# A change to a kernel

A Trainium2 kernel in raw Bass for eight cores. Each change is traced through the code before it is run; then its result is given, and at the end why.

## The inputs

From the reference program:

~~~python
kernel_name = 'mk_seq_postln_d1_jaxref_1024_b865d0'
~~~

The reference program's inputs, by name, type and shape, before any split over the cores:

~~~text
L0_attn_hidden_states: float32 [8, 4096, 1024]
L0_attn_W_qkv: float32 [2048, 1024]
L0_attn_conv_w: float32 [2048, 1, 4]
L0_attn_W_z: float32 [1024, 1024]
L0_attn_W_b: float32 [16, 1024]
L0_attn_W_a: float32 [16, 1024]
L0_attn_dt_bias: float32 [16]
L0_attn_A_log: float32 [16]
L0_attn_norm_weight: float32 [64]
L0_attn_W_out: float32 [1024, 1024]
L0_ffn_w_gate: float32 [4096, 1024]
L0_ffn_w_up: float32 [4096, 1024]
L0_ffn_w_down: float32 [1024, 4096]
~~~

## The kernel

This version passes the check below. Parts that the changes do not touch are left out, as marked.

~~~python
import numpy as np
from contextlib import ExitStack
import concourse.bass as bass
import concourse.mybir as mybir
# ... lines 5 to 11 stand in the diff
D = 1024
NH = 16
NJ = 8
DK = 64
DV = 64
CONV = 2048
INNER = 4096
C = 128
# ... lines 20 to 25 stand in the diff
    NCH = NGR * CPG
    NTT = seq_len // 128
    nc = bass.Bass("TRN2", target_bir_lowering=False)
    x_d = nc.dram_tensor("x", [seq_len, D], F32, kind="ExternalInput").ap()
    wqkv_d = nc.dram_tensor("wqkv", [CONV, D], F32, kind="ExternalInput").ap()
    convw_d = nc.dram_tensor("convw", [CONV, 4], F32, kind="ExternalInput").ap()
    wz_d = nc.dram_tensor("wz", [D, D], F32, kind="ExternalInput").ap()
    wba_d = nc.dram_tensor("wba", [32, D], F32, kind="ExternalInput").ap()
# ... lines 34 to 36 left out
    wout_d = nc.dram_tensor("wout", [D, D], F32, kind="ExternalInput").ap()
    wg_d = nc.dram_tensor("wg", [INNER, D], F32, kind="ExternalInput").ap()
    wu_d = nc.dram_tensor("wu", [INNER, D], F32, kind="ExternalInput").ap()
    wd_d = nc.dram_tensor("wd", [D, INNER], F32, kind="ExternalInput").ap()
    out_d = nc.dram_tensor("out", [seq_len, D], F32, kind="ExternalOutput").ap()
    x1_d = nc.dram_tensor("x1s", [seq_len, D], F32, kind="Internal").ap()
    wdt_d = nc.dram_tensor("wdts", [INNER, D], BF16, kind="Internal").ap()
    bc_d = nc.dram_tensor("bcast", [1, 4096], F32, kind="Internal").ap()
    bc2_d = nc.dram_tensor("bcast2", [1, 64], F32, kind="Internal").ap()
    es = ExitStack()
    def sem(name):
        return es.enter_context(nc.semaphore(name))
    def sbt(name, shape, dt):
        return es.enter_context(nc.sbuf_tensor(name, shape, dt))
    def pst(name, shape, dt):
        return es.enter_context(nc.psum_tensor(name, shape, dt))
# ... lines 53 to 120 left out
    s_om = sem("out_mm")
    s_ov = sem("out_v")
    s_n1 = sem("v_ln_stat")
# ... lines 124 to 163 stand in the diff
    mask_incl = sbt("mask_incl", [128, 128], F32)
    mask_str = sbt("mask_str", [128, 128], F32)
# ... lines 166 to 168 left out
    onecol = sbt("onecol", [128, 1], F32)
    eps5c = sbt("eps5c", [128, 1], F32)
    eps6c = sbt("eps6c", [128, 1], F32)
    cstat = sbt("cstat", [128, 16], F32)
    pbig = pst("pbig", [128, 2048], F32)
    psolA = pst("psolA", [128, 512], F32)
    psolB = pst("psolB", [128, 512], F32)
    psolC = pst("psolC", [128, 512], F32)
    pmisc = pst("pmisc", [128, 512], F32)
    pbbf = pbig[:].bitcast(BF16)
    esA = ExitStack()
    def sA(name, shape, dt):
        return esA.enter_context(nc.sbuf_tensor(name, shape, dt))
# ... lines 182 to 230 left out
    x1t = otm
    esA.close()
# ... lines 233 to 256 stand in the diff
        return qkvs[p0:p0 + 64, oc * 528 + 16 + c0: oc * 528 + 16 + c1]
    def ksl(j, c0, c1):
        oc = 4 + j // 2
        p0 = (j % 2) * 64
        return qkvs[p0:p0 + 64, oc * 528 + 16 + c0: oc * 528 + 16 + c1]
# ... lines 262 to 270 left out
        return pw[:, (2 * i) * 128:(2 * i + 1) * 128]
    def pwo(i):
# ... lines 273 to 287 stand in the diff
        e.dma_start(out=nw_rep[:], in_=nw_d.partition_broadcast(128).squeeze(1)).then_inc(s_ld0, 16)
        n = 0
        for (O, dst, stride) in ((CONV, wqkvT, CONV), (32, wbaT, 32), (D, wzT, D), (D, woutT, D)):
            for r in range(max(1, O // 128)):
# ... lines 292 to 296 left out
                src, w = (stgba, 32) if O == 32 else (stg, 128)
                for ic in range(8):
                    e.dma_start(out=dst[:, ic * stride + r * 128: ic * stride + r * 128 + w],
                                in_=src[:, ic * 128:(ic + 1) * 128], transpose=True).then_inc(s_wt, 16)
            if O == 32:
                for oc in range(16):
                    e.dma_start(out=convw_sb[:, oc * 4:(oc + 1) * 4],
                                in_=convw_d[oc * 128:(oc + 1) * 128, :]).then_inc(s_cw, 16)
# ... lines 305 to 317 left out
    def sync_p1(e, ci):
# ... lines 319 to 323 left out
        e.dma_start(out=bc2_d[0:1, 0:16], in_=Gtm[127:128, :]).then_inc(s_bcW, 16)
        e.wait_ge(s_bcW, 48 * (ci + 1))
        e.wait_ge(s_lam8, ci)
        e.dma_start(out=GCrep[:], in_=bc2_d[0:1, 0:16].partition_broadcast(128).squeeze(1)).then_inc(s_bcG, 16)
    def sync_rep(e, ci, k):
        off = (k // 2) * 2048 + (k % 2) * 1024
        e.wait_ge(s_et, 4 * ci + k)
        e.dma_start(out=repG[:], in_=bc_d[0:1, off:off + 1024].partition_broadcast(128).squeeze(1)).then_inc(s_rg, 16)
# ... lines 332 to 345 left out
    def sync_hn(e, ci):
        tt = ci % CPG
        e.wait_ge(s_om, 2 * ci)
        e.wait_ge(s_og5, ci + 1)
        for ic in range(8):
# ... lines 351 to 353 left out
    def sync_x1(e, ci):
        e.wait_ge(s_n3, ci + 1)
        e.dma_start(out=x1_d[ci * 128:(ci + 1) * 128, :], in_=x1t[:]).then_inc(s_x1s, 16)
# ... lines 357 to 372 left out
                sync_hn(e, ci)
                sync_x1(e, ci)
# ... lines 375 to 410 stand in the diff
        e.affine_select(out=identB[:], in_=identB[:], compare_op=ALU.not_equal, fill=1.0, base=0,
                        pattern=[[-1, 128]], channel_multiplier=1).then_inc(s_gc, 1)
# ... lines 413 to 426 left out
        e.affine_select(out=mask_str[:], in_=mask_str[:], compare_op=ALU.is_gt, fill=NEG, base=0,
# ... lines 428 to 443 left out
    def pool_phase1(e):
        for g in range(NGR):
            t0 = g * GT
            e.wait_ge(s_hnf, 128 * CPG * g)
# ... lines 448 to 482 stand in the diff
            e.wait_ge(s_wt, 128 * 33)
            e.wait_ge(s_vset, 1)
        e.wait_ge(s_apv, 12 * 4 * g)
        for oc in range(16):
            ps = pbig[:, (oc % 4) * 512:((oc % 4) + 1) * 512]
            n = 32 * g + oc
            if n >= 4:
                e.wait_ge(s_qe, n - 3)
            for ic in range(8):
                r = e.matmul(ps, lhsT=wqkvT[:, ic * CONV + oc * 128: ic * CONV + (oc + 1) * 128],
                             rhs=xfm[:, ic * GT:(ic + 1) * GT], start=(ic == 0), stop=(ic == 7))
            r.then_inc(s_qm, 1)
        for oc in range(16):
            ps = pbig[:, (oc % 4) * 512:((oc % 4) + 1) * 512]
            n = 32 * g + 16 + oc
# ... lines 498 to 525 left out
    def pe_p0(e, ci):
# ... lines 527 to 531 left out
        e.transpose(pbig[0:16, 1664:1792], in_=glb[:, tt * 32 + 16:(tt + 1) * 32],
                    identity=identF[:]).then_inc(s_gT, 1)
# ... lines 534 to 579 left out
    def pe_wave(e, ci, w):
# ... lines 581 to 602 left out
        for i, h in enumerate(hs):
            slot = (h // 4) * 2 + (h % 2)
# ... lines 605 to 620 left out
    def pe_out(e, ci):
        e.wait_ge(s_hnf, 128 * (ci + 1))
        e.wait_ge(s_wo, 2 * ci + 2)
        for oc2 in range(2):
# ... lines 625 to 629 left out
            r.then_inc(s_om, 1)
    def pe_phase1(e):
        e.wait_ge(s_gc, 10)
        for g in range(NGR):
# ... lines 634 to 640 left out
            for tt in range(CPG):
# ... lines 642 to 651 left out
                if nx:
                    pe_solve(e, ci + 1, 0)
# ... lines 654 to 726 stand in the diff
        e.memset(eps6c[:], 1e-6)
        e.wait_ge(s_nega, 1)
        e.tensor_scalar(out=negexpA[:], in0=negexpA[:], scalar1=-1.0, scalar2=None,
                        op0=ALU.mult).then_inc(s_nega2, 1)
        e.wait_ge(s_cw, 256)
        e.wait_ge(s_gc, 10)
        for oc in range(16):
            for j in range(4):
                col = (oc * 4 + j) * 128
                e.tensor_scalar(out=diag[:, col:col + 128], in0=identB[:],
                                scalar1=convw_sb[:, oc * 4 + j:oc * 4 + j + 1], scalar2=None, op0=ALU.mult)
# ... lines 738 to 745 left out
    def v_group(e, g):
        for oc in range(16):
            e.wait_ge(s_qm, 32 * g + 16 + oc + 1)
            e.tensor_copy(out=qkvs[:, oc * 528 + 13: oc * 528 + 16],
                          in_=qkvs[:, oc * 528 + 16 + 509: oc * 528 + 16 + 512]).then_inc(s_halo, 1)
        for tt in range(4):
# ... lines 752 to 756 left out
            e.tensor_add(out=sp_t[:], in0=pmisc[:, 16:32], in1=dtb_rep[:]).then_inc(s_ba1, 1)
# ... lines 758 to 764 left out
            e.tensor_scalar(out=lcol, in0=lcol, scalar1=-1.0, scalar2=None, op0=ALU.mult).then_inc(s_ba5, 1)
    def v_p0(e, ci):
# ... lines 767 to 776 left out
        e.tensor_copy(out=Gtm[:], in_=pbig[0:128, 1792:1808]).then_inc(s_gtm, 1)
# ... lines 778 to 841 left out
    def v_wave(e, ci, w):
# ... lines 843 to 871 left out
        for i, h in enumerate(odd):
            slot = (h // 4) * 2 + (h % 2)
            r = e.tensor_copy(out=Sb2[:, slot * DV:(slot + 1) * DV], in_=pmisc[0:128, i * 64:(i + 1) * 64])
        r.then_inc(s_wsb2, 1)
    def v_gate(e, ci):
# ... lines 877 to 882 left out
        e.tensor_reduce(out=sp_t[:], in_=pscr[:].rearrange("p (h d) -> p h d", h=16),
                        axis=AX.X, op=ALU.add).then_inc(s_og3, 1)
# ... lines 885 to 903 left out
    def v_ln(e, ci):
# ... lines 905 to 919 left out
        e.tensor_scalar(out=x1t[:], in0=x1t[:], scalar1=cstat[:, 2:3], scalar2=cstat[:, 6:7],
                        op0=ALU.subtract, op1=ALU.mult).then_inc(s_n3, 1)
    def v_phase1(e):
        v_setup(e)
        for g in range(NGR):
# ... lines 925 to 935 left out
            for tt in range(CPG):
# ... lines 937 to 956 left out
                v_ln(e, ci)
                if nx:
# ... lines 959 to 1127 stand in the diff
        e.wait_ge(s_vset, 1)
        e.wait_ge(s_nega2, 1)
    def s_group(e, g):
        for oc in range(16):
            ps = pbig[:, (oc % 4) * 512:((oc % 4) + 1) * 512]
            e.wait_ge(s_qm, 32 * g + oc + 1)
            if oc == 0:
                e.wait_ge(s_wmm, 2 * 4 * g)
                e.wait_ge(s_ktv, 192 * 4 * g)
            e.activation(out=qkvs[:, oc * 528 + 16: oc * 528 + 16 + GT], in_=ps, func=AF.Identity).then_inc(s_qe, 1)
        for oc in range(16):
            ps = pbig[:, (oc % 4) * 512:((oc % 4) + 1) * 512]
            e.wait_ge(s_qm, 32 * g + 16 + oc + 1)
            e.wait_ge(s_halo, 16 * g + oc + 1)
            e.activation(out=qkvs[:, oc * 528 + 16: oc * 528 + 16 + GT], in_=ps, func=AF.Silu).then_inc(s_qe, 1)
        e.wait_ge(s_og, 4 * g)
        for tt in range(4):
            for zc in range(2):
                ps = psolA[:] if zc == 0 else psolB[:]
                e.wait_ge(s_zm, 8 * g + 2 * tt + zc + 1)
                e.activation(out=zs[:, tt * 1024 + zc * 512: tt * 1024 + (zc + 1) * 512], in_=ps,
                             func=AF.Silu).then_inc(s_ze, 1)
        for tt in range(4):
# ... lines 1151 to 1171 left out
            e.activation(out=sp_t2[:], in_=pmisc[:, 0:16], func=AF.Relu, scale=-1.0).then_inc(s_ba4, 1)
            e.wait_ge(s_ba5, n + 1)
            e.activation(out=btm[:, tt * 16:(tt + 1) * 16], in_=lcol, func=AF.Exp).then_inc(s_ba6, 1)
# ... lines 1175 to 1185 left out
    def s_eh(e, ci, k):
# ... lines 1187 to 1189 left out
        if k < 2:
            if ci >= 2:
                e.wait_ge(s_wu, 2 * (ci - 1))
            dst = par2(Einc, ci, 2048)
        else:
            e.wait_ge(s_sq, 12 * ci)
            dst = Ebs
        e.activation(out=dst[:, h0 * 128:(h0 + 8) * 128], in_=etmp[:], func=AF.Exp).then_inc(s_ex, 1)
    def s_p7(e, ci):
# ... lines 1199 to 1202 left out
        for h in range(NH):
            o = (h // 2) * 128 + (h % 2) * 64
            e.activation(out=xhead(ci, h)[:, 0:64], in_=vtm[:, o:o + 64], func=AF.Identity,
                         scale=btm[:, tt * 16 + h:tt * 16 + h + 1])
# ... lines 1207 to 1215 left out
    def s_wave(e, ci, w):
# ... lines 1217 to 1220 left out
        for i, h in enumerate(hs):
            r = e.activation(out=kbh[:, i * 64:(i + 1) * 64], in_=kslc(ci, h), func=AF.Identity,
                             scale=par2(EGc, ci, NH)[:, h:h + 1])
# ... lines 1224 to 1236 left out
    def s_gate(e, ci):
# ... lines 1238 to 1244 left out
        e.activation(out=sp_t2[:], in_=sp_t2[:], func=AF.Exp, scale=-0.5).then_inc(s_og4, 1)
    def s_ln(e, ci):
# ... lines 1247 to 1249 left out
        e.activation(out=cstat[:, 6:7], in_=cstat[:, 6:7], func=AF.Exp, scale=-0.5).then_inc(s_n2, 1)
    def s_phase1(e):
        s_setup(e)
        for g in range(NGR):
# ... lines 1254 to 1261 left out
            for tt in range(CPG):
# ... lines 1263 to 1276 left out
                    s_solve(e, ci + 1, 0)
                s_ln(e, ci)
# ... lines 1279 to 1312 stand in the diff
            def _(e):
                sync_phase1(e)
                sync_ffn_weights(e)
                sync_ffn(e)
            @blk.gpsimd
# ... lines 1318 to 1324 stand in the diff
                v_phase1(e)
                v_ffn_weights(e)
# ... lines 1327 to 1368 left out
~~~

## The check

Each version is built for the chip and then run in the instruction-level simulator with its race detector on. The run must end, and the outputs must be finite and agree with the reference within bounds. A version can fail by a data race, a semaphore race, a deadlock, NaN or inf, wrong values, a read of memory that it has not written, or a refusal by the build. The simulator fills memory that was never written with NaN and refuses most reads of bytes that still belong to an earlier tile.

## Change 1, to the kernel above

~~~diff
--- before.py
+++ after.py
@@ -5,7 +5,7 @@
 from concourse.bass_utils import run_bass_kernel_spmd
 F32 = mybir.dt.float32
 BF16 = mybir.dt.bfloat16
-I32 = mybir.dt.int32
+F8 = mybir.dt.float8e4
 AF = mybir.ActivationFunctionType
 ALU = mybir.AluOpType
 AX = mybir.AxisListType
@@ -20,6 +20,7 @@
 GT = 512
 LN8 = float(np.log(8.0))
 NEG = -1e30
+MAGIC = 12582912.0
 def build_nc(seq_len=4096):
     NGR = seq_len // GT
     CPG = GT // C
@@ -124,40 +125,37 @@
     s_n2 = sem("s_ln_rs")
     s_n3 = sem("v_ln_out")
     s_x1s = sem("x1_stored")
-    s_vB = sem("v_sgs0")
-    s_amq = [sem("am_ld0"), sem("am_ld1")]
+    s_amq = [sem("am_ld0"), sem("am_ld1"), sem("am_ld2")]
     s_ams = sem("am_abs")
-    s_amv = sem("am_acc")
+    s_amv = sem("am_rowsum")
     s_amt = sem("am_total_mm")
-    s_amc = sem("am_total_v")
-    s_amw = sem("am_total_st")
-    s_aml = sem("am_total_ld")
     s_srep = sem("v_srep")
-    s_twq = [sem("tw_ld0"), sem("tw_ld1")]
+    s_twq = [sem("tw_ld0"), sem("tw_ld1"), sem("tw_ld2")]
+    s_twa = sem("tw_low")
     s_tw = sem("tw_tern")
     s_twm = sem("tw_transposed")
     s_twc = sem("tw_copied")
-    s_tdq = sem("td_ld")
-    s_td = sem("td_tern")
-    s_tdm = sem("td_transposed")
-    s_tdc = sem("td_copied")
-    s_tds = sem("td_stored")
-    s_wd = [sem("wd_ld0"), sem("wd_ld1"), sem("wd_ld2")]
-    s_x1 = [sem("x1_ld0"), sem("x1_ld1")]
+    s_x1 = [sem("x1_ld0"), sem("x1_ld1"), sem("x1_ld2")]
+    s_xqy = sem("v_xq_scaled")
     s_xq = sem("v_xq")
     s_xqm = sem("xq_transposed")
-    s_xqf = sem("v_xqfm")
-    s_gu = sem("gu_mm")
+    s_xqf = sem("xq_copied")
+    s_g = sem("gate_mm")
+    s_u = sem("up_mm")
     s_sil = sem("s_silu")
     s_h = sem("v_h")
+    s_hmx = sem("v_hmax")
+    s_sc = sem("v_hscale")
+    s_ya = sem("s_hq_scaled")
     s_hq = sem("v_hq")
     s_hqm = sem("hq_transposed")
-    s_hqf = sem("v_hqfm")
+    s_hqf = sem("hq_copied")
     s_dn = sem("down_mm")
-    s_pv = sem("v_post")
-    s_ps = sem("s_post")
+    s_pr = sem("v_resid")
+    s_pv = sem("v_stats")
+    s_ps = sem("p_rstd")
     s_po = sem("v_out")
-    s_o = sem("out_stored")
+    s_o = [sem("out_stored0"), sem("out_stored1")]
     identB = sbt("identB", [128, 128], BF16)
     ishB = sbt("ishB", [128, 128], BF16)
     identF = sbt("identF", [128, 128], F32)
@@ -233,24 +231,36 @@
     esB = ExitStack()
     def sB(name, shape, dt):
         return esB.enter_context(nc.sbuf_tensor(name, shape, dt))
-    wgT = sB("wgT", [128, 8 * INNER], BF16)
-    wuT = sB("wuT", [128, 8 * INNER], BF16)
-    wdk = sB("wdk", [128, 3 * 2048], BF16)
-    tfh = sB("tfh", [128, 1024], F32)
-    x1g = sB("x1g", [128, 2 * 1024], F32)
+    wg8 = sB("wg8", [128, 8 * INNER], F8)
+    wu8 = sB("wu8", [128, 8 * INNER], F8)
+    wd8 = sB("wd8", [128, 32 * D], F8)
+    sgs = sB("sgs", [128, 32], F32)
+    srep = sB("srep", [128, 16], F32)
+    ones = sB("ones", [128, 128], F32)
+    mgc = sB("mgc", [128, 1], F32)
+    mhalf = sB("mhalf", [128, 1], F32)
+    esW = ExitStack()
+    def sW(name, shape, dt):
+        return esW.enter_context(nc.sbuf_tensor(name, shape, dt))
+    wst = [sW("wst%d" % i, [128, 4096], F32) for i in range(3)]
+    wlo = sW("wlo", [128, 4096], BF16)
+    wtn = [sW("wtn%d" % i, [128, 4096], BF16) for i in range(2)]
+    esW.close()
+    x1g = [sB("x1g%d" % i, [128, 1024], F32) for i in range(3)]
+    xqy = sB("xqy", [128, 1024], F32)
     xq = sB("xq", [128, 1024], BF16)
     xqfm = sB("xqfm", [128, 2 * 1024], BF16)
+    sil = sB("sil", [128, 2 * 512], F32)
     h2 = sB("h2", [128, 4096], F32)
-    hqfm = sB("hqfm", [128, 2 * 4096], BF16)
-    sgs = sB("sgs", [128, 8], F32)
-    srep = sB("srep", [128, 8], F32)
-    scl = sB("scl", [128, 24], F32)
-    ot2 = sB("ot2", [128, 1024], F32)
-    tscr = sB("tscr", [128, 4096], BF16)
-    hq = tscr
+    hmx = sB("hmx", [128, 8], F32)
+    hq = sB("hq", [128, 4096], BF16)
+    hqfm = sB("hqfm", [128, 4096], BF16)
+    xsc = sB("xsc", [128, 8], F32)
+    hsc = sB("hsc", [128, 8], F32)
+    ot = [sB("ot%d" % i, [128, 1024], F32) for i in range(2)]
+    bst = sB("bst", [128, 12], F32)
+    lnv = sB("lnv", [128, 8], F32)
     esB.close()
-    hqf32 = hqfm[:].bitcast(F32)[:, 0:4096]
-    wstage = [h2[:], hqf32]
     def qsl(j, c0, c1):
         oc = j // 2
         p0 = (j % 2) * 64
@@ -273,15 +283,19 @@
         return pw[:, (2 * i + 1) * 128:(2 * i + 2) * 128]
     def hcol(buf, h):
         return buf[:, h * 128:(h + 1) * 128]
-    AM = ([(wg_d, 0)] * 8) + ([(wu_d, 1)] * 8) + ([(wd_d.rearrange("a (n b) -> (a n) b", b=1024), 2)] * 8)
-    def am_src(n):
-        wv = AM[n][0]
+    def w_src(n):
         r = n % 8
-        return wv[r * 512:(r + 1) * 512, :].rearrange("(a p) b -> p a b", p=128)
-    def tw_src(n):
-        wv = wg_d if n < 8 else wu_d
+        if n < 16:
+            wv = wg_d if n < 8 else wu_d
+            return wv[r * 512:(r + 1) * 512, :].rearrange("(a p) b -> p a b", p=128)
+        return wd_d[r * 128:(r + 1) * 128, :].rearrange("p (a b) -> p a b", a=4)
+    def w_dst(n, q):
         r = n % 8
-        return wv[r * 512:(r + 1) * 512, :].rearrange("(a p) b -> p a b", p=128)
+        if n < 16:
+            wv = wg8 if n < 8 else wu8
+            row = (r * 4 + q) * 128
+            return wv[:].rearrange("p (i o) -> p i o", i=8)[:, :, row:row + 128]
+        return wd8[:].rearrange("p (k o) -> p k o", k=32)[:, 8 * q:8 * q + 8, r * 128:(r + 1) * 128]
     def sync_weights(e):
         e.dma_start(out=dtb_rep[:], in_=dtb_d.partition_broadcast(128).squeeze(1)).then_inc(s_ld0, 16)
         e.dma_start(out=negexpA[:], in_=alog_d.partition_broadcast(128).squeeze(1)).then_inc(s_ld0, 16)
@@ -375,36 +389,28 @@
     def sync_ffn_weights(e):
         e.wait_ge(s_x1s, 16 * NCH)
         e.wait_ge(s_om, 2 * NCH)
-        for n in range(0, 24, 2):
-            e.wait_ge(s_ams, max(0, n - 1))
-            e.dma_start(out=h2[:].rearrange("p (a b) -> p a b", a=4), in_=am_src(n)).then_inc(s_amq[0], 16)
-        e.wait_ge(s_amc, 1)
-        e.dma_start(out=bc2_d[0:1, 32:35], in_=sgs[0:1, 4:7]).then_inc(s_amw, 16)
-        e.wait_ge(s_amw, 16)
-        e.dma_start(out=srep[:, 0:3], in_=bc2_d[0:1, 32:35].partition_broadcast(128).squeeze(1)).then_inc(s_aml, 16)
-        e.wait_ge(s_ams, 24)
-        for n in range(0, 16, 2):
-            e.wait_ge(s_tw, max(0, n - 1))
-            e.dma_start(out=h2[:].rearrange("p (a b) -> p a b", a=4), in_=tw_src(n)).then_inc(s_twq[0], 16)
-        e.wait_ge(s_tw, 16)
-        for r in range(8):
-            e.wait_ge(s_td, r)
-            e.dma_start(out=h2[:], in_=wd_d[r * 128:(r + 1) * 128, :]).then_inc(s_tdq, 16)
-            e.wait_ge(s_tdc, r + 1)
-            e.dma_start(out=wdt_d[:, r * 128:(r + 1) * 128].rearrange("(a p) b -> p a b", p=128),
-                        in_=hqfm[:, 0:4096].rearrange("p (a b) -> p a b", a=32)).then_inc(s_tds, 16)
+        for n in range(24):
+            if n >= 3:
+                e.wait_ge(s_ams, n - 2)
+            e.dma_start(out=wst[n % 3][:].rearrange("p (a b) -> p a b", a=4), in_=w_src(n)).then_inc(s_amq[n % 3], 16)
+        for n in range(24):
+            e.wait_ge(s_ams, 22 + min(2, n))
+            if n >= 3:
+                e.wait_ge(s_tw, n - 2)
+            e.dma_start(out=wst[n % 3][:].rearrange("p (a b) -> p a b", a=4), in_=w_src(n)).then_inc(s_twq[n % 3], 16)
     def sync_ffn(e):
-        for ti in range(NTT + 1):
-            if ti < NTT:
-                if ti >= 2:
-                    e.wait_ge(s_po, ti - 1)
-                e.dma_start(out=x1g[:, (ti % 2) * 1024:(ti % 2) * 1024 + 1024],
-                            in_=x1_d[ti * 128:(ti + 1) * 128, :]).then_inc(s_x1[ti % 2], 16)
-            if ti >= 1:
-                pi = ti - 1
-                e.wait_ge(s_po, pi + 1)
-                e.dma_start(out=out_d[pi * 128:(pi + 1) * 128, :], in_=ot2[:]).then_inc(s_o, 16)
-        e.wait_ge(s_o, 16 * NTT)
+        e.wait_ge(s_twm, 96)
+        for t in range(NTT + 2):
+            if t < NTT:
+                if t >= 3:
+                    e.wait_ge(s_pr, t - 2)
+                e.dma_start(out=x1g[t % 3][:], in_=x1_d[t * 128:(t + 1) * 128, :]).then_inc(s_x1[t % 3], 16)
+            if t >= 2:
+                p = t - 2
+                e.wait_ge(s_po, p + 1)
+                e.dma_start(out=out_d[p * 128:(p + 1) * 128, :], in_=ot[p % 2][:]).then_inc(s_o[p % 2], 16)
+        e.wait_ge(s_o[0], 16 * (NTT // 2))
+        e.wait_ge(s_o[1], 16 * (NTT // 2))
     def pool_setup(e):
         e.memset(identB[:], 0.0).then_inc(s_gc, 1)
         e.wait_ge(s_gc, 1)
@@ -448,35 +454,11 @@
             for tt in range(4):
                 e.dma_start(out=xbst[:, tt * 1024:(tt + 1) * 1024],
                             in_=x_d[t0 + tt * 128: t0 + (tt + 1) * 128, :]).then_inc(s_xb, 16)
-    def pool_ffn_weights(e):
-        e.wait_ge(s_x1s, 16 * NCH)
-        e.wait_ge(s_om, 2 * NCH)
-        for n in range(1, 24, 2):
-            e.wait_ge(s_ams, max(0, n - 1))
-            e.dma_start(out=hqf32.rearrange("p (a b) -> p a b", a=4), in_=am_src(n)).then_inc(s_amq[1], 16)
-        e.wait_ge(s_ams, 24)
-        for n in range(1, 16, 2):
-            e.wait_ge(s_tw, max(0, n - 1))
-            e.dma_start(out=hqf32.rearrange("p (a b) -> p a b", a=4), in_=tw_src(n)).then_inc(s_twq[1], 16)
-    def pool_wd(e, grp):
-        par = (grp % 3) * 2048
-        e.dma_start(out=wdk[:, par:par + 2048].rearrange("p (a b) -> p a b", a=2),
-                    in_=wdt_d[grp * 256:(grp + 1) * 256, :].rearrange("(a p) b -> p a b", p=128)
-                    ).then_inc(s_wd[grp % 3], 16)
     def pool_ffn(e):
-        e.wait_ge(s_tds, 128)
-        e.wait_ge(s_twm, 16)
-        for pi in range(NTT):
-            e.wait_ge(s_dn, 16 * pi)
-            for grp in range(3):
-                pool_wd(e, grp)
-            for grp in range(13):
-                e.wait_ge(s_dn, 16 * pi + grp + 1)
-                pool_wd(e, grp + 3)
-    def wd_loaded(pi, grp):
-        slot = grp % 3
-        per = (6, 5, 5)[slot]
-        return 16 * (pi * per + grp // 3 + 1)
+        for p in range(NTT):
+            e.wait_ge(s_pv, p + 1)
+            e.tensor_tensor(out=lnv[:, 4 + p % 2:5 + p % 2], in0=lnv[:, 2 + p % 2:3 + p % 2], in1=mhalf[:],
+                            op=ALU.pow).then_inc(s_ps, 1)
     def pe_group(e, g):
         e.wait_ge(s_xf, 512 * (g + 1))
         if g == 0:
@@ -654,73 +636,86 @@
                     pe_solve(e, ci + 1, 1)
     def pe_ffn_weights(e):
         e.wait_ge(s_x1s, 16 * NCH)
-        e.wait_ge(s_amv, 24)
-        e.matmul(pmisc[0:1, 0:3], lhsT=onecol[:], rhs=sgs[:, 0:3], start=True, stop=True).then_inc(s_amt, 1)
-        for n in range(16):
+        e.wait_ge(s_amv, 1)
+        e.matmul(pmisc[:, 0:3], lhsT=ones[:], rhs=sgs[:, 24:27], start=True, stop=True).then_inc(s_amt, 1)
+        e.wait_ge(s_srep, 1)
+        for n in range(24):
             e.wait_ge(s_tw, n + 1)
-            e.wait_ge(s_twc, n)
-            for s_ in range(32):
-                r = e.transpose(pbbf[:, s_ * 128:(s_ + 1) * 128], in_=tscr[:, s_ * 128:(s_ + 1) * 128],
-                                identity=identB[:])
-            r.then_inc(s_twm, 1)
-        for n in range(8):
-            e.wait_ge(s_td, n + 1)
-            e.wait_ge(s_twc, 16)
-            e.wait_ge(s_tdc, n)
-            for kk in range(32):
-                r = e.transpose(pbbf[:, kk * 128:(kk + 1) * 128], in_=tscr[:, kk * 128:(kk + 1) * 128],
-                                identity=identB[:])
-            r.then_inc(s_tdm, 1)
-        e.wait_ge(s_tdc, 8)
-    def pe_down(e, pi):
-        e.wait_ge(s_hqf, pi + 1)
-        e.wait_ge(s_po, pi)
-        for grp in range(16):
-            par = (grp % 3) * 2048
-            e.wait_ge(s_wd[grp % 3], wd_loaded(pi, grp))
-            for a in range(2):
-                kk = grp * 2 + a
-                for oc in range(2):
-                    r = e.matmul(psolA[:] if oc == 0 else psolB[:],
-                                 lhsT=hqfm[:, (pi % 2) * 4096 + kk * 128:(pi % 2) * 4096 + (kk + 1) * 128],
-                                 rhs=wdk[:, par + a * 1024 + oc * 512: par + a * 1024 + (oc + 1) * 512],
-                                 start=(kk == 0), stop=(kk == 31))
-            r.then_inc(s_dn, 1)
+            for q in range(4):
+                f = 4 * n + q
+                if f >= 4:
+                    e.wait_ge(s_twc, f - 3)
+                for i in range(8):
+                    r = e.transpose(pbbf[:, q * 1024 + i * 128: q * 1024 + (i + 1) * 128],
+                                    in_=wtn[n % 2][:, q * 1024 + i * 128: q * 1024 + (i + 1) * 128],
+                                    identity=identB[:])
+                r.then_inc(s_twm, 1)
+    TB = [psolC[:].bitcast(BF16), pmisc[:].bitcast(BF16)]
+    def pe_xt(e, t):
+        e.wait_ge(s_xq, t + 1)
+        if t >= 1:
+            e.wait_ge(s_hqf, 4 * (t - 1))
+        for ic in range(8):
+            r = e.transpose(TB[0][:, ic * 128:(ic + 1) * 128], in_=xq[:, ic * 128:(ic + 1) * 128], identity=identB[:])
+        r.then_inc(s_xqm, 1)
+    def pe_ht(e, t, q):
+        e.wait_ge(s_hq, 4 * t + q + 1)
+        if q >= 2:
+            e.wait_ge(s_hqf, 4 * t + q - 1)
+        elif q == 0:
+            e.wait_ge(s_xqf, min(t + 2, NTT))
+        else:
+            e.wait_ge(s_hqf, 4 * t)
+        for i in range(8):
+            kk = 8 * q + i
+            r = e.transpose(TB[q % 2][:, i * 128:(i + 1) * 128], in_=hq[:, kk * 128:(kk + 1) * 128],
+                            identity=identB[:])
+        r.then_inc(s_hqm, 1)
+    def pe_gu(e, t, cc):
+        n = 8 * t + cc
+        xb = (t % 2) * 1024
+        psg = pbig[:, ((2 * cc) % 4) * 512:(((2 * cc) % 4) + 1) * 512]
+        psu = pbig[:, ((2 * cc + 1) % 4) * 512:(((2 * cc + 1) % 4) + 1) * 512]
+        if n >= 2:
+            e.wait_ge(s_sil, n - 1)
+        for ic in range(8):
+            r = e.matmul(psg, lhsT=xqfm[:, xb + ic * 128: xb + (ic + 1) * 128],
+                         rhs=wg8[:, ic * INNER + cc * 512: ic * INNER + (cc + 1) * 512],
+                         start=(ic == 0), stop=(ic == 7))
+        r.then_inc(s_g, 1)
+        if n >= 2:
+            e.wait_ge(s_h, n - 1)
+        for ic in range(8):
+            r = e.matmul(psu, lhsT=xqfm[:, xb + ic * 128: xb + (ic + 1) * 128],
+                         rhs=wu8[:, ic * INNER + cc * 512: ic * INNER + (cc + 1) * 512],
+                         start=(ic == 0), stop=(ic == 7))
+        r.then_inc(s_u, 1)
+    def pe_down(e, t):
+        e.wait_ge(s_pr, t)
+        for kk in range(32):
+            if kk % 8 == 0:
+                e.wait_ge(s_hqf, 4 * t + kk // 8 + 1)
+            for oc in range(2):
+                r = e.matmul(psolA[:] if oc == 0 else psolB[:], lhsT=hqfm[:, kk * 128:(kk + 1) * 128],
+                             rhs=wd8[:, kk * 1024 + oc * 512: kk * 1024 + (oc + 1) * 512],
+                             start=(kk == 0), stop=(kk == 31))
+        r.then_inc(s_dn, 1)
     def pe_ffn(e):
-        for ti in range(NTT + 1):
-            if ti >= 1:
-                pe_down(e, ti - 1)
-            if ti < NTT:
-                xb = (ti % 2) * 1024
-                e.wait_ge(s_xq, ti + 1)
-                e.wait_ge(s_xqf, ti)
-                for ic in range(8):
-                    r = e.transpose(psolC[:].bitcast(BF16)[:, ic * 128:(ic + 1) * 128],
-                                    in_=xq[:, ic * 128:(ic + 1) * 128], identity=identB[:])
-                r.then_inc(s_xqm, 1)
-                e.wait_ge(s_xqf, ti + 1)
-                for cc in range(8):
-                    psg = pbig[:, ((2 * cc) % 4) * 512:(((2 * cc) % 4) + 1) * 512]
-                    psu = pbig[:, ((2 * cc + 1) % 4) * 512:(((2 * cc + 1) % 4) + 1) * 512]
-                    if cc >= 2:
-                        e.wait_ge(s_h, 8 * ti + cc - 1)
-                    elif ti >= 1:
-                        e.wait_ge(s_hqf, ti)
-                    for ic in range(8):
-                        e.matmul(psg, lhsT=xqfm[:, xb + ic * 128: xb + (ic + 1) * 128],
-                                 rhs=wgT[:, ic * INNER + cc * 512: ic * INNER + (cc + 1) * 512],
-                                 start=(ic == 0), stop=(ic == 7))
-                    for ic in range(8):
-                        r = e.matmul(psu, lhsT=xqfm[:, xb + ic * 128: xb + (ic + 1) * 128],
-                                     rhs=wuT[:, ic * INNER + cc * 512: ic * INNER + (cc + 1) * 512],
-                                     start=(ic == 0), stop=(ic == 7))
-                    r.then_inc(s_gu, 1)
-                e.wait_ge(s_hq, ti + 1)
-                e.wait_ge(s_h, 8 * ti + 8)
-                for kk in range(32):
-                    r = e.transpose(pbbf[:, kk * 128:(kk + 1) * 128], in_=hq[:, kk * 128:(kk + 1) * 128],
-                                    identity=identB[:])
-                r.then_inc(s_hqm, 1)
+        e.wait_ge(s_twc, 96)
+        pe_xt(e, 0)
+        for t in range(NTT):
+            e.wait_ge(s_xqf, t + 1)
+            for cc in range(8):
+                pe_gu(e, t, cc)
+                if t >= 1 and cc < 4:
+                    pe_ht(e, t - 1, cc)
+                if t + 1 < NTT and cc == 5:
+                    pe_xt(e, t + 1)
+            if t >= 1:
+                pe_down(e, t - 1)
+        for q in range(4):
+            pe_ht(e, NTT - 1, q)
+        pe_down(e, NTT - 1)
     def v_setup(e):
         e.memset(onecol[:], 1.0)
         e.memset(eps5c[:], 1e-5)
@@ -959,169 +954,118 @@
                     v_solve(e, ci + 1, 1)
     def v_ffn_weights(e):
         e.wait_ge(s_x1s, 16 * NCH)
-        e.memset(sgs[:], 0.0).then_inc(s_vB, 1)
+        e.memset(ones[:], 1.0)
+        e.memset(mgc[:], MAGIC)
+        e.memset(mhalf[:], -0.5)
+        e.wait_ge(s_ams, 24)
+        e.tensor_reduce(out=sgs[:, 24:27], in_=sgs[:, 0:24].rearrange("p (w n) -> p w n", w=3),
+                        axis=AX.X, op=ALU.add).then_inc(s_amv, 1)
+        e.wait_ge(s_amt, 1)
+        e.tensor_scalar(out=srep[:, 0:3], in0=pmisc[:, 0:3], scalar1=1.0 / (INNER * D), scalar2=1e-5,
+                        op0=ALU.mult, op1=ALU.max)
+        e.drain()
+        e.tensor_scalar(out=srep[:, 3:6], in0=srep[:, 0:3], scalar1=0.5, scalar2=None, op0=ALU.mult)
+        e.tensor_scalar(out=srep[:, 6:9], in0=srep[:, 0:3], scalar1=-0.5, scalar2=None,
+                        op0=ALU.mult).then_inc(s_srep, 1)
+        e.wait_ge(s_srep, 1)
         for n in range(24):
-            col = AM[n][1]
-            e.wait_ge(s_ams, n + 1)
-            if n > 0:
-                e.wait_ge(s_amv, n)
-            e.tensor_add(out=sgs[:, col:col + 1], in0=sgs[:, col:col + 1],
-                         in1=sgs[:, 3 + n % 2:4 + n % 2]).then_inc(s_amv, 1)
-        e.wait_ge(s_amt, 1)
-        e.tensor_copy(out=sgs[0:1, 4:7], in_=pmisc[0:1, 0:3]).then_inc(s_amc, 1)
-        e.wait_ge(s_aml, 16)
-        e.tensor_scalar(out=srep[:, 0:3], in0=srep[:, 0:3], scalar1=1.0 / (INNER * D), scalar2=1e-5,
-                        op0=ALU.mult, op1=ALU.max)
-        e.drain()
-        e.reciprocal(out=srep[:, 3:6], in_=srep[:, 0:3]).then_inc(s_srep, 1)
-        e.wait_ge(s_srep, 1)
-        for n in range(16):
-            dst, sc = (wgT, 3) if n < 8 else (wuT, 4)
-            src = wstage[n % 2]
-            r4 = n % 8
-            e.wait_ge(s_twq[n % 2], 16 * (n // 2 + 1))
-            e.wait_ge(s_twm, n)
-            e.tensor_scalar(out=tscr[:], in0=src, scalar1=srep[:, sc:sc + 1], scalar2=0.5,
-                            op0=ALU.mult, op1=ALU.is_gt)
-            e.tensor_scalar(out=wdk[:, 0:4096], in0=src, scalar1=srep[:, sc:sc + 1], scalar2=-0.5,
-                            op0=ALU.mult, op1=ALU.is_lt)
-            e.drain()
-            e.tensor_sub(out=tscr[:], in0=tscr[:], in1=wdk[:, 0:4096]).then_inc(s_tw, 1)
-            e.wait_ge(s_twm, n + 1)
-            for a in range(4):
-                for ic in range(8):
-                    o = ic * INNER + (r4 * 4 + a) * 128
-                    r = e.tensor_copy(out=dst[:, o:o + 128], in_=pbbf[:, (a * 8 + ic) * 128:(a * 8 + ic + 1) * 128])
-            r.then_inc(s_twc, 1)
-        for n in range(8):
-            e.wait_ge(s_tdq, 16 * (n + 1))
-            e.wait_ge(s_tdm, n)
-            e.tensor_scalar(out=tscr[:], in0=h2[:], scalar1=srep[:, 5:6], scalar2=0.5, op0=ALU.mult, op1=ALU.is_gt)
-            e.tensor_scalar(out=hqfm[:, 4096:8192], in0=h2[:], scalar1=srep[:, 5:6], scalar2=-0.5,
-                            op0=ALU.mult, op1=ALU.is_lt)
-            e.drain()
-            e.tensor_sub(out=tscr[:], in0=tscr[:], in1=hqfm[:, 4096:8192]).then_inc(s_td, 1)
-            e.wait_ge(s_tdm, n + 1)
-            e.wait_ge(s_tds, 16 * n)
-            for kk in range(32):
-                r = e.tensor_copy(out=hqfm[:, kk * 128:(kk + 1) * 128], in_=pbbf[:, kk * 128:(kk + 1) * 128])
-            r.then_inc(s_tdc, 1)
-        e.wait_ge(s_tds, 128)
-    def v_xquant(e, ti):
-        scb = 12 * (ti % 2)
-        xsl = x1g[:, (ti % 2) * 1024:(ti % 2) * 1024 + 1024]
-        tq1 = hqfm[:].bitcast(I32)[:, (ti % 2) * 2048:(ti % 2) * 2048 + 2048]
-        e.wait_ge(s_x1[ti % 2], 16 * (ti // 2 + 1))
-        e.wait_ge(s_xqm, ti)
-        if ti >= 2:
-            e.wait_ge(s_dn, 16 * (ti - 1))
-        e.drain()
-        e.tensor_reduce(out=scl[:, scb:scb + 1], in_=xsl, axis=AX.X, op=ALU.max, apply_absolute_value=True)
-        e.drain()
-        e.tensor_scalar(out=scl[:, scb:scb + 1], in0=scl[:, scb:scb + 1], scalar1=1e-5, scalar2=None, op0=ALU.max)
-        e.drain()
-        e.reciprocal(out=scl[:, scb + 1:scb + 2], in_=scl[:, scb:scb + 1])
-        e.drain()
-        e.tensor_scalar(out=scl[:, scb + 1:scb + 2], in0=scl[:, scb + 1:scb + 2], scalar1=127.0, scalar2=None,
-                        op0=ALU.mult)
-        e.tensor_scalar(out=scl[:, scb + 2:scb + 3], in0=scl[:, scb:scb + 1], scalar1=1.0 / 127.0, scalar2=None,
-                        op0=ALU.mult)
-        e.drain()
-        e.tensor_mul(out=scl[:, scb + 3:scb + 4], in0=scl[:, scb + 2:scb + 3], in1=srep[:, 0:1])
-        e.tensor_mul(out=scl[:, scb + 4:scb + 5], in0=scl[:, scb + 2:scb + 3], in1=srep[:, 1:2])
-        e.drain()
-        e.tensor_scalar(out=tq1[:, 0:1024], in0=xsl, scalar1=scl[:, scb + 1:scb + 2], scalar2=512.5,
-                        op0=ALU.mult, op1=ALU.add)
-        e.drain()
-        e.scalar_tensor_tensor(out=tfh[:], in0=xsl, scalar=scl[:, scb + 1:scb + 2], in1=tq1[:, 0:1024],
-                               op0=ALU.mult, op1=ALU.subtract)
-        e.drain()
-        e.tensor_scalar(out=tfh[:], in0=tfh[:], scalar1=-512.5, scalar2=-1.0, op0=ALU.is_lt, op1=ALU.mult)
-        e.drain()
-        e.scalar_tensor_tensor(out=xq[:], in0=tfh[:], scalar=-512.0, in1=tq1[:, 0:1024],
-                               op0=ALU.add, op1=ALU.add).then_inc(s_xq, 1)
-    def v_mid(e, ti):
-        scb = 12 * (ti % 2)
-        tq1 = hqfm[:].bitcast(I32)[:, (ti % 2) * 2048:(ti % 2) * 2048 + 2048]
-        e.wait_ge(s_xqm, ti + 1)
-        for ic in range(8):
-            r = e.tensor_copy(out=xqfm[:, (ti % 2) * 1024 + ic * 128:(ti % 2) * 1024 + (ic + 1) * 128],
-                              in_=psolC[:].bitcast(BF16)[:, ic * 128:(ic + 1) * 128])
-        r.then_inc(s_xqf, 1)
-        for cc in range(8):
-            psu = pbig[:, ((2 * cc + 1) % 4) * 512:(((2 * cc + 1) % 4) + 1) * 512]
-            e.wait_ge(s_sil, 8 * ti + cc + 1)
-            e.scalar_tensor_tensor(out=h2[:, cc * 512:(cc + 1) * 512], in0=psu, scalar=scl[:, scb + 4:scb + 5],
-                                   in1=ot2[:, (cc % 2) * 512:(cc % 2) * 512 + 512],
-                                   op0=ALU.mult, op1=ALU.mult).then_inc(s_h, 1)
-        e.wait_ge(s_hqm, ti)
-        e.drain()
-        e.tensor_reduce(out=scl[:, scb + 5:scb + 6], in_=h2[:], axis=AX.X, op=ALU.max, apply_absolute_value=True)
-        e.drain()
-        e.tensor_scalar(out=scl[:, scb + 5:scb + 6], in0=scl[:, scb + 5:scb + 6], scalar1=1e-5, scalar2=None,
-                        op0=ALU.max)
-        e.drain()
-        e.reciprocal(out=scl[:, scb + 6:scb + 7], in_=scl[:, scb + 5:scb + 6])
-        e.drain()
-        e.tensor_scalar(out=scl[:, scb + 6:scb + 7], in0=scl[:, scb + 6:scb + 7], scalar1=127.0, scalar2=None,
-                        op0=ALU.mult)
-        for w2 in range(4):
-            hsl = h2[:, w2 * 1024:(w2 + 1) * 1024]
-            e.drain()
-            e.tensor_scalar(out=tq1[:, 0:1024], in0=hsl, scalar1=scl[:, scb + 6:scb + 7], scalar2=512.5,
-                            op0=ALU.mult, op1=ALU.add)
-            e.drain()
-            e.scalar_tensor_tensor(out=tfh[:], in0=hsl, scalar=scl[:, scb + 6:scb + 7], in1=tq1[:, 0:1024],
-                                   op0=ALU.mult, op1=ALU.subtract)
-            e.drain()
-            e.tensor_scalar(out=tfh[:], in0=tfh[:], scalar1=-512.5, scalar2=-1.0, op0=ALU.is_lt, op1=ALU.mult)
-            e.drain()
-            r = e.scalar_tensor_tensor(out=hq[:, w2 * 1024:(w2 + 1) * 1024], in0=tfh[:], scalar=-512.0,
-                                       in1=tq1[:, 0:1024], op0=ALU.add, op1=ALU.add)
-        r.then_inc(s_hq, 1)
-        e.drain()
-        e.scalar_tensor_tensor(out=scl[:, scb + 7:scb + 8], in0=scl[:, scb + 5:scb + 6], scalar=1.0 / 127.0,
-                               in1=srep[:, 2:3], op0=ALU.mult, op1=ALU.mult)
-        e.wait_ge(s_hqm, ti + 1)
-        for kk in range(32):
-            r = e.tensor_copy(out=hqfm[:, (ti % 2) * 4096 + kk * 128:(ti % 2) * 4096 + (kk + 1) * 128],
-                              in_=pbbf[:, kk * 128:(kk + 1) * 128])
-        r.then_inc(s_hqf, 1)
-    def v_post(e, pi):
-        scb = 12 * (pi % 2)
-        pxb = (pi % 2) * 1024
-        e.wait_ge(s_dn, 16 * (pi + 1))
-        e.drain()
-        e.wait_ge(s_o, 16 * pi)
-        e.scalar_tensor_tensor(out=ot2[:, 0:512], in0=psolA[:], scalar=scl[:, scb + 7:scb + 8],
-                               in1=x1g[:, pxb: pxb + 512], op0=ALU.mult, op1=ALU.add)
-        e.scalar_tensor_tensor(out=ot2[:, 512:1024], in0=psolB[:], scalar=scl[:, scb + 7:scb + 8],
-                               in1=x1g[:, pxb + 512: pxb + 1024], op0=ALU.mult, op1=ALU.add)
-        e.drain()
-        e.scalar_tensor_tensor(out=h2[:, 0:1024], in0=ot2[:], scalar=1.0, in1=ot2[:], op0=ALU.mult, op1=ALU.mult)
-        e.drain()
-        e.tensor_reduce(out=scl[:, scb + 8:scb + 9], in_=ot2[:], axis=AX.X, op=ALU.add)
-        e.tensor_reduce(out=scl[:, scb + 9:scb + 10], in_=h2[:, 0:1024], axis=AX.X, op=ALU.add)
-        e.drain()
-        e.tensor_scalar(out=scl[:, scb + 8:scb + 9], in0=scl[:, scb + 8:scb + 9], scalar1=1.0 / D, scalar2=None,
-                        op0=ALU.mult)
-        e.tensor_scalar(out=scl[:, scb + 9:scb + 10], in0=scl[:, scb + 9:scb + 10], scalar1=1.0 / D, scalar2=None,
-                        op0=ALU.mult)
-        e.drain()
-        e.tensor_mul(out=scl[:, scb + 10:scb + 11], in0=scl[:, scb + 8:scb + 9], in1=scl[:, scb + 8:scb + 9])
-        e.drain()
-        e.tensor_sub(out=scl[:, scb + 9:scb + 10], in0=scl[:, scb + 9:scb + 10],
-                     in1=scl[:, scb + 10:scb + 11]).then_inc(s_pv, 1)
-        e.wait_ge(s_ps, pi + 1)
-        e.tensor_scalar(out=ot2[:], in0=ot2[:], scalar1=scl[:, scb + 8:scb + 9], scalar2=scl[:, scb + 11:scb + 12],
+            m = n // 8
+            e.wait_ge(s_twq[n % 3], 16 * (n // 3 + 1))
+            e.wait_ge(s_tw, n)
+            e.tensor_scalar(out=wlo[:], in0=wst[n % 3][:], scalar1=srep[:, 6 + m:7 + m], scalar2=None,
+                            op0=ALU.is_lt).then_inc(s_twa, 1)
+            e.wait_ge(s_twa, n + 1)
+            if n >= 2:
+                e.wait_ge(s_twm, 4 * (n - 1))
+            e.scalar_tensor_tensor(out=wtn[n % 2][:], in0=wst[n % 3][:], scalar=srep[:, 3 + m:4 + m], in1=wlo[:],
+                                   op0=ALU.is_gt, op1=ALU.subtract).then_inc(s_tw, 1)
+    def v_xquant(e, t):
+        src = x1g[t % 3]
+        e.wait_ge(s_x1[t % 3], 16 * (t // 3 + 1))
+        if t >= 2:
+            e.wait_ge(s_sil, 8 * (t - 1))
+        e.drain()
+        e.tensor_reduce(out=xsc[:, 0:1], in_=src[:], axis=AX.X, op=ALU.max, apply_absolute_value=True)
+        e.drain()
+        e.tensor_scalar(out=xsc[:, 1:2], in0=xsc[:, 0:1], scalar1=1e-5, scalar2=1.0 / 127.0, op0=ALU.max, op1=ALU.mult)
+        e.drain()
+        e.reciprocal(out=xsc[:, 2:3], in_=xsc[:, 1:2])
+        e.tensor_mul(out=xsc[:, 4 + 2 * (t % 2):5 + 2 * (t % 2)], in0=xsc[:, 1:2], in1=srep[:, 0:1])
+        e.tensor_mul(out=xsc[:, 5 + 2 * (t % 2):6 + 2 * (t % 2)], in0=xsc[:, 1:2], in1=srep[:, 1:2])
+        e.drain()
+        e.tensor_scalar(out=xqy[:], in0=src[:], scalar1=xsc[:, 2:3], scalar2=MAGIC, op0=ALU.mult,
+                        op1=ALU.add).then_inc(s_xqy, 1)
+        e.wait_ge(s_xqy, t + 1)
+        e.wait_ge(s_xqm, t)
+        e.tensor_scalar(out=xq[:], in0=xqy[:], scalar1=-MAGIC, scalar2=None, op0=ALU.add).then_inc(s_xq, 1)
+    def v_h(e, t, cc):
+        n = 8 * t + cc
+        psu = pbig[:, ((2 * cc + 1) % 4) * 512:(((2 * cc + 1) % 4) + 1) * 512]
+        e.wait_ge(s_u, n + 1)
+        e.wait_ge(s_sil, n + 1)
+        if t >= 1 and cc == 0:
+            e.wait_ge(s_hq, 4 * t)
+        e.scalar_tensor_tensor(out=h2[:, cc * 512:(cc + 1) * 512], in0=psu,
+                               scalar=xsc[:, 5 + 2 * (t % 2):6 + 2 * (t % 2)],
+                               in1=sil[:, (cc % 2) * 512:(cc % 2) * 512 + 512],
+                               op0=ALU.mult, op1=ALU.mult).then_inc(s_h, 1)
+        e.wait_ge(s_h, n + 1)
+        e.tensor_reduce(out=hmx[:, cc:cc + 1], in_=h2[:, cc * 512:(cc + 1) * 512], axis=AX.X, op=ALU.max,
+                        apply_absolute_value=True).then_inc(s_hmx, 1)
+    def v_hquant(e, t):
+        e.wait_ge(s_hmx, 8 * t + 8)
+        e.tensor_reduce(out=hsc[:, 0:1], in_=hmx[:], axis=AX.X, op=ALU.max)
+        e.drain()
+        e.tensor_scalar(out=hsc[:, 1:2], in0=hsc[:, 0:1], scalar1=1e-5, scalar2=1.0 / 127.0, op0=ALU.max, op1=ALU.mult)
+        e.drain()
+        e.reciprocal(out=hsc[:, 2:3], in_=hsc[:, 1:2]).then_inc(s_sc, 1)
+        e.tensor_mul(out=hsc[:, 4 + t % 2:5 + t % 2], in0=hsc[:, 1:2], in1=srep[:, 2:3])
+        if t >= 1:
+            e.wait_ge(s_hqm, 4 * t)
+        for q in range(4):
+            e.wait_ge(s_ya, 4 * t + q + 1)
+            e.tensor_scalar(out=hq[:, q * 1024:(q + 1) * 1024], in0=h2[:, q * 1024:(q + 1) * 1024],
+                            scalar1=-MAGIC, scalar2=None, op0=ALU.add).then_inc(s_hq, 1)
+    def v_post(e, p):
+        o = ot[p % 2]
+        e.wait_ge(s_dn, p + 1)
+        if p >= 2:
+            e.wait_ge(s_o[p % 2], 16 * (p // 2))
+            e.wait_ge(s_po, p - 1)
+        e.scalar_tensor_tensor(out=o[:, 0:512], in0=psolA[:], scalar=hsc[:, 4 + p % 2:5 + p % 2],
+                               in1=x1g[p % 3][:, 0:512], op0=ALU.mult, op1=ALU.add)
+        e.scalar_tensor_tensor(out=o[:, 512:1024], in0=psolB[:], scalar=hsc[:, 4 + p % 2:5 + p % 2],
+                               in1=x1g[p % 3][:, 512:1024], op0=ALU.mult, op1=ALU.add).then_inc(s_pr, 1)
+        e.wait_ge(s_pr, p + 1)
+        e.bn_stats(out=bst[:, 0:6], in_=o[:, 0:512])
+        e.bn_stats(out=bst[:, 6:12], in_=o[:, 512:1024])
+        e.drain()
+        e.bn_aggr(out=lnv[:, 0:2], in_=bst[:])
+        e.drain()
+        e.tensor_copy(out=lnv[:, 6 + p % 2:7 + p % 2], in_=lnv[:, 0:1])
+        e.tensor_scalar(out=lnv[:, 2 + p % 2:3 + p % 2], in0=lnv[:, 1:2], scalar1=1e-5, scalar2=None,
+                        op0=ALU.add).then_inc(s_pv, 1)
+    def v_norm(e, p):
+        o = ot[p % 2]
+        e.wait_ge(s_ps, p + 1)
+        e.tensor_scalar(out=o[:], in0=o[:], scalar1=lnv[:, 6 + p % 2:7 + p % 2], scalar2=lnv[:, 4 + p % 2:5 + p % 2],
                         op0=ALU.subtract, op1=ALU.mult).then_inc(s_po, 1)
     def v_ffn(e):
-        for ti in range(NTT + 1):
-            if ti < NTT:
-                v_xquant(e, ti)
-                v_mid(e, ti)
-            if ti >= 1:
-                v_post(e, ti - 1)
+        e.wait_ge(s_twm, 96)
+        v_xquant(e, 0)
+        for t in range(NTT):
+            for cc in range(8):
+                v_h(e, t, cc)
+                if cc == 1 and t >= 2:
+                    v_norm(e, t - 2)
+                if cc == 3 and t + 1 < NTT:
+                    v_xquant(e, t + 1)
+            v_hquant(e, t)
+            if t >= 1:
+                v_post(e, t - 1)
+        v_norm(e, NTT - 2)
+        v_post(e, NTT - 1)
+        v_norm(e, NTT - 1)
     def s_setup(e):
         e.wait_ge(s_ld0, 48)
         e.activation(out=negexpA[:], in_=negexpA[:], func=AF.Exp).then_inc(s_nega, 1)
@@ -1279,34 +1223,43 @@
                 if nx:
                     s_solve(e, ci + 1, 1)
     def s_ffn_weights(e):
-        e.wait_ge(s_vB, 1)
+        e.wait_ge(s_x1s, 16 * NCH)
         for n in range(24):
-            e.wait_ge(s_amq[n % 2], 16 * (n // 2 + 1))
-            if n >= 2:
-                e.wait_ge(s_amv, n - 1)
+            e.wait_ge(s_amq[n % 3], 16 * (n // 3 + 1))
             e.wait_ge(s_ams, n)
-            e.activation(out=tscr[:], in_=wstage[n % 2], func=AF.Abs,
-                         accum_out=sgs[:, 3 + n % 2:4 + n % 2]).then_inc(s_ams, 1)
+            e.activation(out=wtn[0][:], in_=wst[n % 3][:], func=AF.Abs, accum_out=sgs[:, n:n + 1]).then_inc(s_ams, 1)
+        for n in range(24):
+            for q in range(4):
+                e.wait_ge(s_twm, 4 * n + q + 1)
+                e.activation(out=w_dst(n, q), in_=pbbf[:, q * 1024:(q + 1) * 1024].rearrange("p (i o) -> p i o", i=8),
+                             func=AF.Copy, saturate=False).then_inc(s_twc, 1)
+    def a_xt(e, t):
+        e.wait_ge(s_xqm, t + 1)
+        e.activation(out=xqfm[:, (t % 2) * 1024:(t % 2) * 1024 + 1024], in_=TB[0], func=AF.Copy).then_inc(s_xqf, 1)
+    def a_ht(e, t, q):
+        e.wait_ge(s_hqm, 4 * t + q + 1)
+        e.activation(out=hqfm[:, q * 1024:(q + 1) * 1024], in_=TB[q % 2], func=AF.Copy).then_inc(s_hqf, 1)
     def s_ffn(e):
-        for ti in range(NTT + 1):
-            if ti < NTT:
-                scb = 12 * (ti % 2)
-                e.wait_ge(s_o, 16 * max(0, ti - 1))
-                for cc in range(8):
-                    psg = pbig[:, ((2 * cc) % 4) * 512:(((2 * cc) % 4) + 1) * 512]
-                    e.wait_ge(s_gu, 8 * ti + cc + 1)
-                    if 8 * ti + cc >= 2:
-                        e.wait_ge(s_h, 8 * ti + cc - 1)
-                    e.activation(out=ot2[:, (cc % 2) * 512:(cc % 2) * 512 + 512], in_=psg, func=AF.Silu,
-                                 scale=scl[:, scb + 3:scb + 4]).then_inc(s_sil, 1)
-            if ti >= 1:
-                pscb = 12 * ((ti - 1) % 2)
-                e.wait_ge(s_pv, ti)
-                e.activation(out=scl[:, pscb + 11:pscb + 12], in_=scl[:, pscb + 9:pscb + 10], func=AF.Ln,
-                             bias=eps5c[:, 0:1])
-                e.drain()
-                e.activation(out=scl[:, pscb + 11:pscb + 12], in_=scl[:, pscb + 11:pscb + 12], func=AF.Exp,
-                             scale=-0.5).then_inc(s_ps, 1)
+        a_xt(e, 0)
+        for t in range(NTT):
+            for cc in range(8):
+                n = 8 * t + cc
+                psg = pbig[:, ((2 * cc) % 4) * 512:(((2 * cc) % 4) + 1) * 512]
+                e.wait_ge(s_g, n + 1)
+                if n >= 2:
+                    e.wait_ge(s_h, n - 1)
+                e.activation(out=sil[:, (cc % 2) * 512:(cc % 2) * 512 + 512], in_=psg, func=AF.Silu,
+                             scale=xsc[:, 4 + 2 * (t % 2):5 + 2 * (t % 2)]).then_inc(s_sil, 1)
+                if t >= 1 and cc < 4:
+                    a_ht(e, t - 1, cc)
+                if t + 1 < NTT and cc == 5:
+                    a_xt(e, t + 1)
+            e.wait_ge(s_sc, t + 1)
+            for q in range(4):
+                e.activation(out=h2[:, q * 1024:(q + 1) * 1024], in_=h2[:, q * 1024:(q + 1) * 1024], func=AF.Identity,
+                             scale=hsc[:, 2:3], bias=mgc[:, 0:1]).then_inc(s_ya, 1)
+        for q in range(4):
+            a_ht(e, NTT - 1, q)
     with es:
         with nc.Block() as blk:
             @blk.sync
@@ -1318,7 +1271,6 @@
             def _(e):
                 pool_setup(e)
                 pool_phase1(e)
-                pool_ffn_weights(e)
                 pool_ffn(e)
             @blk.vector
             def _(e):
~~~

### Trace

1. Hunks in order.
- Constants: `I32` goes, `F8` and `MAGIC` come.
- Semaphores: load sets become three deep; `s_twa`, `s_g`, `s_u`, `s_hmx`, `s_sc`, `s_ya`, `s_pr`, `s_xqy` are new; the `s_td*`, `s_wd`, `s_aml` families go.
- Buffers: fp8 weights resident, `esW` staging closed, then activation buffers over the same bytes.
- `w_src`, `w_dst`: tile addressing.
- Sync: loads in three slots, x1 in, out store.
- Pool: weight loads become one `ALU.pow` per tile.
- PE: transposes per quarter, `pe_xt`, `pe_ht`, `pe_gu`, `pe_down`; banks pbig 0-3, psolA/B/C, pmisc.
- Vector: ternary step, quantization, post, norm.
- Scalar: abs sums, fp8 copies, PSUM copies, scaling.
- Block: one Pool call removed.

2. Space. Old FFN set per partition: 64+64+12+4+8+2+4+16+16+4+8 KiB, about 202. New: 96 of fp8 weights, plus 72 of staging (48+8+16) against 66 of activations, about 169. It shrinks. Banks: pbig 4 plus four singles is 8, unchanged.

3. Does staging overwrite live phase-one data? The first DMA follows `e.wait_ge(s_x1s, 16 * NCH)` and `s_om`. The x1 store waits on `s_n3`, the last Vector op of the chunk, itself after the `s_n2` work on Scalar. Vector, Scalar and PE wait on `s_x1s` too. Some phase-one readers stand in lines left out; the printed chain covers the tail.

4. Abs loop. Load 3 into slot 0 waits `s_ams >= 1`, the read of load 0; load 23 waits 23-2=21, which is activation 20. In the second pass load 0 waits 22 (activation 21, slot 0), load 1 waits 23, load 2 waits 24; load 3 waits `s_tw >= 1`. Each slot has its own semaphore, so one load per semaphore is in flight, which is what the Trainium skill's DMA page asks. `sgs` lost its memset: is `accum_out` adding to unset bytes? The old code reused columns 3 and 4 without clearing and added each to a total, so it overwrites; columns 0..23 are each written before the reduce behind `s_ams >= 24`.

5. Totals. `ones` and `sgs[:, 24:27]` precede `s_amv`; the fp32 matmul sums partitions into all 128 rows of pmisc, removing the DRAM broadcast. `srep` 0:3, drain, 3:9, then `s_srep`. Ternary: (w > 0.5s) - (w < -0.5s), the same rule as before without the reciprocal. `wlo` is read after `s_twa`; overwritten after `s_tw >= n`. `wtn` slot at n=2 waits `s_twm >= 4`, all four quarters of n=0; n=23 waits 88. `wtn[0]` as abs scratch is finished by `s_ams >= 24`.

6. Transposes. Quarter q is 1024 bf16 = 2 KiB = bank q. f=4 waits `s_twc >= 1`, f=95 waits 92: copy f-4 done, so PE and Scalar never share a bank. `w_dst` for gate: block i holds columns i*128 on partitions, rows (4r+q)*128; destination i*4096+row, as `pe_gu` reads. For down: inner block 8q+i, output r*128, destination k*1024+o, as `pe_down` reads. Values -1, 0, 1 are exact in fp8. The mixed bf16 by fp8 matmul and the `saturate=False` argument: the Trainium skill does not say whether a stationary and moving operand may differ so; this remains a build risk.

7. Overlay of activations on staging. x1g and xqy fall on wst0, h2 on wst1/wst2, hq and hqfm on wst2, wlo, wtn0, ot on wtn0/wtn1. Sync and Vector wait `s_twm >= 96`, after the last wtn read, which follows every ternary read. Scalar's first new write follows `s_xqm`, Pool's follows `s_pv`. Covered.

8. psolC and pmisc. `pe_xt(t+1)` waits `s_hqf >= 4t`, so all copies of ht(t-1) are out. `pe_ht(t,0)` waits `s_xqf >= t+2`; q=1 waits `s_hqf >= 4t`; q=2,3 wait for the copy two before. At the end, ht(NTT-1,0) waits, beside `s_hq`, only `s_xqf >= NTT`, while ht(NTT-2,2) used psolC later: is that copy ordered? `pe_down(NTT-2)` stands in between and waits `s_hqf >= 4*(NTT-2)+4`. It is.

9. pbig in `pe_gu`: cc=0 uses banks 0,1, cc=1 uses 2,3. n=2 waits `s_sil >= 1`, then `s_h >= 1`; the pattern carries from cc=7 to the next tile. First use follows `s_twc >= 96`. `sil` halves: Scalar waits `s_h >= n-1`. psolA/B: `pe_down(t)` waits `s_pr >= t`, post(t-1).

10. Single `hqfm`: a_ht(t) waits `s_hqm`, raised by PE after `pe_down(t-1)`; the Trainium skill's TensorE page has matmuls completing in program order. `xqfm` slot t%2 is likewise behind gu(t-2). `h2`: v_h of the next tile waits `s_hq >= 4t`, after Scalar's in-place `s_ya`. `hq` waits `s_hqm >= 4t`. `hsc[:, 2:3]` is rewritten only after all `s_ya` of the earlier tile. `xsc` pair for t+1 waits `s_sil >= 8t`, the silus of t-1.

11. Statistics. `lnv` 2,4,6 + parity: post(2) runs in trip 3, after norm(0) in trip 2, which waited `s_ps >= 1`. Pool reads and writes SBUF only. The two `bn_stats` follow `s_pr`; aggregation sits between drains. The op `pow` on Pool is not described by the Trainium skill; a second build risk.

12. Deadlock. Sync trip t: load t, then store t-2 after norm(t-2), done at Vector trip t, cc=1; load t+1 follows and is needed at cc=3. Load 3 wants `s_pr >= 1`, post(0), Vector trip 1. PE trip t needs hquant(t-1), already past; hquant(t) waits `s_hqm >= 4t`, PE cc 0..3 of the same trip. post(t-1) waits `s_dn >= t`, PE's tail of trip t, needing post(t-2). Last: ht(NTT-1), down, post, norm, store; `s_o` reaches 16*(NTT//2) each, NTT even. ot slot reuse waits the store. No cycle.

13. Numbers. 12582912 is 1.5*2^23, so adding it in fp32 rounds to integers; `xqy` and `h2` store fp32, and subtracting gives at most 127, exact in bf16. Dequantization uses max/127 times the weight scale; rsqrt uses variance + 1e-5, as before.

14. Weighing: no race, cycle or wrong index was found. The riskiest access is psolC at the last tile, closed by `pe_down`'s wait on `s_hqf`. What remains is builder acceptance of mixed operands and Pool `pow`. The forecast is a pass.

Verdict before the run: it passes the check (chance of passing: 77 in 100).

### Result

The version passed the check.

## Why change 1 passed

A near version read memory that it had not written, or went out of bounds:

~~~text
RuntimeError: Attempt to read data for sbuf tensor mgc (id: 93) accessed memory that's potentially conflicting with
  - wtn1 (line 242, 
~~~

From that version to this one:

~~~diff
--- before.py
+++ after.py
@@ -238,4 +238,6 @@
     srep = sB("srep", [128, 16], F32)
     ones = sB("ones", [128, 128], F32)
+    mgc = sB("mgc", [128, 1], F32)
+    mhalf = sB("mhalf", [128, 1], F32)
     esW = ExitStack()
     def sW(name, shape, dt):
@@ -259,6 +261,4 @@
     bst = sB("bst", [128, 12], F32)
     lnv = sB("lnv", [128, 8], F32)
-    mgc = sB("mgc", [128, 1], F32)
-    mhalf = sB("mhalf", [128, 1], F32)
     esB.close()
     def qsl(j, c0, c1):
~~~

The place that could most easily have broken is the pair of constants written before the weight staging and read after it. `v_ffn_weights` starts with `e.memset(mgc[:], MAGIC)` and `e.memset(mhalf[:], -0.5)`. The ternary loop then fills `wtn[n % 2]`. Only in the FFN loop does Scalar read `bias=mgc[:, 0:1]`, and Pool `in1=mhalf[:]`.

Buffers declared after `esW.close()` reuse the staging bytes. The activation buffers are safe there because they are first written after the staging is finished, for example behind `e.wait_ge(s_twm, 96)`. An early memset has no such protection. Here `mgc` and `mhalf` are declared before `esW = ExitStack()`, with `ones` and `srep`, so no staging tensor shares their bytes.

The near version declared them after `lnv`. Activation buffers come to about 66 KiB at that point, and `wtn1` covers 64 to 72 KiB of the staging, so `mgc` lay on `wtn1`. Its message names that pair: reading `mgc` touched memory conflicting with `wtn1`. The message is cut, but in the printed code the only writer of `wtn1` is the ternary step at odd n, first at n=1 and last at n=23. `mhalf` had the same flaw, not shown by the message.

The deciding rule comes from the code's allocation order and the message.

The trace in hindsight. The outcome was right, but the deciding place was not examined. Step 7 traced the overlay and closed it for the activation buffers; it never asked which constants are written before the staging and read after it. Step 14 named psolC as the riskiest access instead; step 8 closes that one correctly.



Step 3 rested partly on left-out lines, and said so. The pass settles the two build doubts for this builder and simulator: the bf16 by fp8 matmul with `saturate=False` in step 6, and Pool `pow` in step 11. It settles neither for a chip.

To carry over. When a change closes a staging scope and lays later buffers over its bytes, list every buffer written before or during staging and read afterwards, and check that each is declared before the scope opens.
